# A change to a kernel

A Trainium2 kernel in raw Bass. Each change is traced through the code before it is run; then its result is given, and at the end why.

## The inputs

From the reference program:

~~~python
kernel_name = 'mk_xattn_ffn_d1_seqx_r8_259e78'
~~~

The reference program's inputs, by name, type and shape:

~~~text
x: float32 [4, 512, 128]
ctx_1024: float32 [4, 32, 128]
L0_xattn_Wq: float32 [128, 128]
L0_xattn_Wkv: float32 [128, 256]
L0_xattn_Wout: float32 [128, 128]
L0_xattn_bout: float32 [128]
L0_ffn_slot_query: float32 [1, 16, 128]
L0_ffn_d_Wq: float32 [128, 128]
L0_ffn_d_Wk: float32 [128, 128]
L0_ffn_d_Wv: float32 [128, 128]
L0_ffn_d_Wo: float32 [128, 128]
L0_ffn_d_bq: float32 [128]
L0_ffn_d_bk: float32 [128]
L0_ffn_d_bv: float32 [128]
L0_ffn_d_bo: float32 [128]
L0_ffn_c_Wq: float32 [128, 128]
L0_ffn_c_Wk: float32 [128, 128]
L0_ffn_c_Wv: float32 [128, 128]
L0_ffn_c_Wo: float32 [128, 128]
L0_ffn_c_bq: float32 [128]
L0_ffn_c_bk: float32 [128]
L0_ffn_c_bv: float32 [128]
L0_ffn_c_bo: float32 [128]
L0_ffn_e_ln_g: float32 [16, 128]
L0_ffn_e_ln_b: float32 [16, 128]
L0_ffn_e_W1: float32 [16, 128, 512]
L0_ffn_e_b1: float32 [16, 512]
L0_ffn_e_Wg: float32 [16, 128, 512]
L0_ffn_e_bg: float32 [16, 512]
L0_ffn_e_W2: float32 [16, 512, 128]
L0_ffn_e_b2: float32 [16, 128]
~~~

## The kernel

This version passes the check below. Parts that the changes do not touch are left out, as marked.

~~~python
from contextlib import ExitStack
import concourse.bass as bass
from concourse import mybir
F32 = mybir.dt.float32
BF16 = mybir.dt.bfloat16
ALU = mybir.AluOpType
ACT = mybir.ActivationFunctionType
AX = mybir.AxisListType
P = 128
B = 4
T = 512
NT = T // P
D = 128
H = 16
DH = D // H
MEM = 32
KEYS = MEM + T
S = 16
# ... lines 19 to 21 left out
SCALE = DH ** -0.5
BIG = -1.0e30
HG = 4
NGB = H // HG
NGROUPS = B * NGB
LEAD = 2
TICKS = 14
UNITS = 11
Q_TERMS = [0, 0, 1, 1, 2, 0]
K_TERMS = [0, 1, 0, 1, 0, 2]
SHIFT_ROW = 2 * DH * len(Q_TERMS)
SLOTS = NGROUPS + 2
A_STATS, A_RSTD, A_NORM, A_T, A_Q, A_K, A_V, A_VM = 0, 2, 4, 7, 9, 13, 28, 30
A_END = A_VM + 3
# ... lines 36 to 41 left out
READ = 1
# ... lines 43 to 45 left out
    slot, tick = slot + tick // TICKS, tick % TICKS
# ... lines 47 to 49 left out
    slot, tick = slot + tick // TICKS, tick % TICKS
    at = slot - NGB - 1
    return (at // NGB, at % NGB * TICKS + tick) if at >= 0 and at // NGB < B - 1 else (None, -1)
PROJ_USES = {A_T: "xnT", A_Q: "q", A_K: "k", A_V: "v", A_VM: "vmem"}
def count_uses():
    first = ["ctxT", "kmem"] + [(0, n) for n in PROJ_USES.values()]
    second = []
    for slot in range(-LEAD, SLOTS):
# ... lines 58 to 74 left out
    one = {P_ATT: "att", P_OUT: "out", P_T: "xn2T", P_QC: "qc", P_KD: "kd", P_VD: "vd", P_SUM: "sum"}
    return [(b, one[n])] if n in one else []
# ... lines 77 to 82 stand in the diff
            return ctx.enter_context(nc.sbuf_tensor(name, shape, dt))
# ... lines 84 to 87 left out
        score_bank = [ps(f"score_bank{n}", [P, 512]) for n in range(3)]
        scoreT_bank = [ps(f"scoreT_bank{n}", [P, 512]) for n in range(2)]
        pv_bank = ps("pv_bank", [P, 512])
        area0 = ps("area0", [P, 512])
        area1 = ps("area1", [P, 512])
        x = sb("x", [P, B, NT, D])
        xn = sb("xn", [P, NT, D])
        xnT = sb("xnT", [P, T])
        ctx_in = sb("ctx_in", [P, D])
        ctxT = sb("ctxT", [P, B, HG, MEM])
        wq_cols = sb("wq_cols", [P, D])
        wk_cols = sb("wk_cols", [P, D])
# ... lines 100 to 103 left out
        cw = {n: sb(f"cw_{n}", [P, D]) for n in "qkvo"}
# ... lines 105 to 114 left out
        ident = sb("ident", [P, P])
# ... lines 116 to 120 left out
        zero_rows = sb("zero_rows", [4 * H // 2, T], BF16)
# ... lines 122 to 127 left out
        mhalf = sb("mhalf", [P, NT])
# ... lines 129 to 133 left out
        kp = sb("kp", [P, 3, KEYS], BF16)
        kmem = sb("kmem", [P, 3, B * MEM], BF16)
        res = sb("res", [P, T])
        resk = sb("resk", [P, T])
        q_stack = [sb(f"q_stack{n}", [P, H // 2, T], BF16) for n in range(2)]
# ... lines 139 to 165 left out
        k0 = k_stack[0][:, :, :].rearrange("p h n -> p (h n)").bitcast(F32)
        k1 = k_stack[1][:, :, :].rearrange("p h n -> p (h n)").bitcast(F32)
        q0 = q_stack[0][:, :, :].rearrange("p h n -> p (h n)").bitcast(F32)
# ... lines 169 to 176 left out
        b1_rows = oT[:, :, :]
        bg_rows = q1.rearrange("p (g n) -> p g n", g=NGB)
        hT = probs[0][:, 8, :].rearrange("p (e c) -> p e c", c=32)
        uvT = [probs[0][:, 9, :], probs[0][:, 10, :]]
        ub = [probs[1][:, 8, :], probs[1][:, 9, :]]
        gb = [probs[1][:, 10, :], res[:, :]]
        uv = [resk[:, :], qp[:, 0:2, :].rearrange("p a n -> p (a n)").bitcast(F32)]
        ysb = xn[:, :, :].rearrange("p t d -> p (t d)")
# ... lines 185 to 190 stand in the diff
        o_mv = sb("o_mv", [B * S, 2])
        h_rows = sb("h_rows", [B * S, D])
        o2T = sb("o2T", [P, B, S])
        kcT = sb("kcT", [P, B, S])
        vcT = sb("vcT", [P, B, S])
# ... lines 196 to 202 stand in the diff
        names = ("x_in0 x_in1 attn_w_in ctx_in_sem slot_w_in late_w_in bout_in rows_in w1_in wg_in w2_in b1_in out_done consts pool_const "
                 "stats_done rstd_done vare_done norm_done area0_filled area0_drained area1_filled "
                 "q_first k_first res_done q_second q_third mem_copied kmem_part v_ready scores_ready scores_reduced max_chain "
                 "scoreT_ready exp_done diag_done pv_done oT_copied shift_row slotq_done qd_done "
# ... lines 207 to 213 stand in the diff
         q_first, k_first, res_done, q_second, q_third, mem_copied, kmem_part, v_ready, scores_ready, scores_reduced,
         max_chain, scoreT_ready, exp_done, diag_done, pv_done, oT_copied, shift_row, slotq_done, qd_done,
# ... lines 216 to 222 stand in the diff
        k_stacked = [sem(f"k_stacked{b}") for b in range(B)]
# ... lines 224 to 227 left out
        NK_DMA = 16 * (2 * len(K_TERMS))
# ... lines 229 to 231 left out
        def unit_of_scores(group, k):
# ... lines 233 to 238 stand in the diff
            k = 0 if name[0] < B - 1 else (n - AREA1[(B - 1, "tok", 0)]) % len(finish_banks)
            bank_of[name], previous[name] = finish_banks[k], last_in.get(k)
# ... lines 241 to 251 left out
        def _(sp):
# ... lines 253 to 256 left out
            def stack_q(b, part):
                for t in range(len(Q_TERMS)):
                    if Q_TERMS[t] == part:
                        sp.dma_start(q_stack[b % 2][2 * DH * t:2 * DH * (t + 1), :, :],
                                     qp[:, part, :]).then_inc(q_stacked[b], 16)
            def stack_k(b, part):
                for t in range(len(K_TERMS)):
                    if K_TERMS[t] == part:
                        for g in range(2):
# ... lines 266 to 303 stand in the diff
                if slot == -1:
# ... lines 305 to 308 left out
                    sp.dma_start(db["q"][:, :], i["L0_ffn_d_bq"].rearrange("(d o) -> d o", o=1)).then_inc(slot_w_in, 16)
# ... lines 310 to 317 stand in the diff
                            sp.dma_start(dw[n][:, :], i[f"L0_ffn_d_W{n}"]).then_inc(late_w_in, 16)
                        sp.dma_start(cw[n][:, :], i[f"L0_ffn_c_W{n}"]).then_inc(late_w_in, 16)
# ... lines 320 to 342 left out
            for dst, name in ((bg_rows, "L0_ffn_e_bg"), (b1_rows, "L0_ffn_e_b1")):
                if name == "L0_ffn_e_b1":
                    sp.wait_ge(pv_done, NGROUPS)
# ... lines 346 to 348 left out
                for jj in range(HG):
# ... lines 350 to 356 stand in the diff
            for n in range(2):
                sp.wait_ge(out_sent[n], 16 * B)
        @block.gpsimd
        def _(pool):
# ... lines 361 to 369 left out
            def rstd_of(n, done_stats, v, mvs, r, s_v, s_r):
# ... lines 371 to 373 left out
                nc.gpsimd.tensor_tensor(r, v, mhalf[:, :], ALU.pow).then_inc(s_r, 1)
            def cut(n, parts, left, s_stacked):
                if s_stacked is not None:
                    pool.wait_ge(s_stacked[0], s_stacked[1])
                pool.wait_ge(q_second, n + 1)
                nc.gpsimd.tensor_tensor(parts[2], left, parts[1], ALU.subtract).then_inc(q_third, 1)
            def cut_q(b):
# ... lines 381 to 389 stand in the diff
                pool.wait_ge(exp_done, UNITS * group + (4, 8, 10)[n])
# ... lines 391 to 396 left out
            def add_row(n, b, row, normalised):
                pool.wait_ge(normalised, b + 1)
                xb = x[:, b, :, :]
                nc.gpsimd.tensor_tensor(xb, xb, row[:, :].unsqueeze(1).broadcast_to([P, NT, D]),
                                        ALU.add).then_inc(n, 1)
# ... lines 402 to 415 stand in the diff
            const(nc.gpsimd.affine_select(out=head_of[:, :], in_=head_of[:, :], compare_op=ALU.is_ge, fill=0.0,
                                          base=DH - 1, pattern=[[DH, H]], channel_multiplier=-1))
# ... lines 418 to 461 left out
            nc.gpsimd.tensor_scalar(vare[0:B * S, 0:1], o_mv[:, 1:2], EPS, None, ALU.add).then_inc(o_pool, 1)
            pool.wait_ge(o_pool, 2)
            nc.gpsimd.tensor_tensor(rstd[0:B * S, 0:1], vare[0:B * S, 0:1], mhalf[0:B * S, 0:1],
                                    ALU.pow).then_inc(o_pool, 1)
            pool.wait_ge(kcT_copied, 2)
            for b in range(B):
# ... lines 468 to 481 stand in the diff
            for dst, src in ((wq_cols, wq[:, :]), (wk_cols, wkv[:, 0:D])):
                src = src.rearrange("k (s g d) -> k g d s", s=H // 2, g=2)
                for g in range(2):
                    nc.scalar.activation(dst[:, 64 * g:64 * (g + 1)].rearrange("k (d s) -> k d s", d=DH),
                                         src[:, g, :, :], ACT.Copy).then_inc(cols_done, 1)
            act.wait_ge(area0_filled, AREA0["ctxT"] + 1)
# ... lines 488 to 490 left out
            nc.scalar.activation(kmem[:, 0, :], area0[:, 0:P], ACT.Copy).then_inc(kmem_part, 1)
            def slot_queries():
                act.wait_ge(area0_filled, AREA0["slotT"] + 1)
                nc.scalar.activation(slotsT[:, :], area0[:, 0:S], ACT.Copy).then_inc(area0_drained, 1)
                act.wait_ge(area0_filled, AREA0["slotq"] + 1)
                nc.scalar.activation(qdT[:, :], area0[:, 0:S], ACT.Identity,
                                     bias=db["q"][:, 0:1]).then_inc(area0_drained, 1)
# ... lines 498 to 504 stand in the diff
                        act.wait_ge(q_stacked[b - 1], NQ_DMA[b - 1])
                    nc.scalar.activation(qp[:, 0, :], area0[:, :], ACT.Copy).then_inc(q_first, 1)
                if step == A_Q + 3:
                    act.wait_ge(res_done, 2 * b + 1)
                    nc.scalar.activation(qp[:, 1, :], res[:, :], ACT.Copy).then_inc(q_second, 1)
                if step == A_K + READ:
# ... lines 511 to 517 stand in the diff
                if step == A_V + READ:
                    act.wait_ge(area0_filled, AREA0[(b, "v")] + 1)
                    if b < 2:
                        act.wait_ge(consts, (2, 4)[b])
# ... lines 522 to 528 stand in the diff
                if uses:
                    act_waits, bank = AREA1[uses[0]] + 1, bank_of[uses[0]]
                if n == P_ATT:
                    act.wait_ge(area1_filled, act_waits)
                    nc.scalar.activation(attT[:, :], bank[:, :], ACT.Copy).then_inc(attT_done, 1)
# ... lines 534 to 548 left out
                if n - 1 in P_SD:
                    c = P_SD.index(n - 1)
                    bank = bank_of[(b, "sd", c)]
# ... lines 552 to 557 left out
            def exp_unit(group, u):
# ... lines 559 to 562 left out
                nc.scalar.activation(probs[group % 2][:, u, :], scoreT_bank[m % 2][:, :], ACT.Exp,
                                     scale=SCALE).then_inc(exp_done, 1)
# ... lines 565 to 572 left out
            for slot in range(-LEAD, SLOTS):
                for tick in range(TICKS):
# ... lines 575 to 581 left out
                    if b is not None:
                        project(b, n)
                    b, n = finish_step(slot, tick - READ)
                    if b is not None:
# ... lines 586 to 591 stand in the diff
                                 ACT.Copy).then_inc(hT_copied, 1)
            nc.scalar.activation(o_T[:, :], area1[:, B * S:2 * B * S], ACT.Copy).then_inc(hT_copied, 1)
            def copy_uvT(g):
                act.wait_ge(uvT_ready, g + 1)
# ... lines 596 to 610 stand in the diff
                                 bias=cb["v"][:, 0:1]).then_inc(kcT_copied, 1)
            for c in range(2):
                act.wait_ge(vo_ready, c + 1)
                nc.scalar.activation(vo[:, 2 * c:2 * c + 2, :, :].rearrange("p b c d -> p (b c d)"),
# ... lines 615 to 631 stand in the diff
            shift_bank = area0[:, :].bitcast(BF16)
            def use0(name):
                if AREA0[name]:
                    pe.wait_ge(area0_drained, AREA0[name])
# ... lines 636 to 644 left out
            def slot_queries():
                pe.wait_ge(slot_w_in, 16 * 4)
                use0("slotT")
                nc.tensor.transpose(area0[:, 0:S], slots[:, :], ident[0:S, 0:S]).then_inc(area0_filled, 1)
                use0("slotq")
                nc.tensor.matmul(area0[:, 0:S], dw["q"][:, :], slotsT[:, :], start=True,
# ... lines 651 to 674 stand in the diff
                tile, heads = unit_of_scores(group, k)
                if k == 0 and gl == 0:
                    pe.wait_ge(q_stacked[b], NQ_DMA[b])
                    pe.wait_ge(k_stacked[b], NK_DMA)
                    if b < 2:
                        pe.wait_ge(stack_init, 32 * (b + 1))
# ... lines 681 to 686 stand in the diff
                q, keys = q_stack[b % 2], k_stack[b % 2]
                cols = scores_cols(tile)
                first = True
                def masked(h, t, at, lo, hi):
# ... lines 691 to 693 left out
                    first = False
# ... lines 695 to 711 left out
            def scoreT_unit(group, u):
# ... lines 713 to 718 left out
                bank = scoreT_bank[m % 2]
# ... lines 720 to 758 left out
            def finish(b, n):
                for name in finish_uses(b, n):
                    use1(name)
                    bank = bank_of[name]
# ... lines 763 to 842 left out
            nc.tensor.matmul(area0[0:B * S, 0:D], adT[:, :, :].rearrange("p b s -> p (b s)"), dw["o"][:, :],
                             start=True, stop=True).then_inc(oh_ready, 1)
            pe.wait_ge(o_chain, 7)
# ... lines 846 to 861 stand in the diff
                pe.wait_ge(uv_done, g + 1)
                if g >= 2:
                    pe.wait_ge(uvT_copied, g - 1)
                for c in range(FC):
                    mm = nc.tensor.transpose(scoreT_bank[g % 2][:, P * c:P * (c + 1)], uv[g % 2][:, c::FC], ident[:, :])
                mm.then_inc(uvT_ready, 1)
            def down(g):
# ... lines 869 to 901 stand in the diff
                if pair >= 3:
                    pe.wait_ge(c_shifted, pair - 2)
                for r in range(2):
                    t = 2 * half + r
# ... lines 906 to 908 left out
            def c_transpose(pair):
# ... lines 910 to 912 left out
                for c in range(4):
                    mm = nc.tensor.transpose(scoreT_bank[pair % 2][:, P * c:P * (c + 1)],
                                             c_prob[pair % 2][:, P * c:P * (c + 1)], ident[:, :])
                mm.then_inc(c_transposed, 1)
            def c_mix(pair):
                b, half = divmod(pair, 2)
# ... lines 919 to 925 stand in the diff
                                              c_probT[pair % 2][:, P * (2 * r + c):P * (2 * r + c + 1)],
                                              vo[:, b, c, :], start=(c == 0), stop=(c == 1))
                mm.then_inc(c_mixed, 1)
# ... lines 929 to 946 left out
        def _(dve):
            U32 = mybir.dt.uint32
# ... lines 949 to 964 left out
            def values_ones(n):
                for j in range(HG):
                    nc.vector.memset(v_mem[n][32 * j:32 * j + 32, :, 32 * j + DH:32 * j + DH + 1], 1.0).then_inc(ones_set, 1)
                nc.vector.memset(v_aug[n][:, :, :, DH:DH + 1], 1.0).then_inc(consts, 1)
            def project(b, step):
                if step == A_STATS:
                    dve.wait_ge(x_in0 if b == 0 else x_in1, 16 if b == 0 else 16 * (B - 1))
                    norm_stats(b, x[:, b, :, :], stats, mv, stats_done, tile_stats)
                if step == A_NORM:
                    if b:
                        dve.wait_ge(area0_filled, AREA0[(b - 1, "xnT")] + 1)
                    normalise(b, x[:, b, :, :], xn, mv, rstd, rstd_done, norm_done)
                if step == A_Q + 2:
                    dve.wait_ge(q_first, b + 1)
                    if b:
                        dve.wait_ge(q_third, 2 * b - 1)
                    nc.vector.tensor_tensor(res[:, :], area0[:, :], qp[:, 0, :], ALU.subtract).then_inc(res_done, 1)
                    dve.wait_ge(res_done, 2 * b + 1)
                    dve.sem_inc(area0_drained, 1)
                if step == A_K + 2:
# ... lines 985 to 991 stand in the diff
                    dve.wait_ge(area0_filled, AREA0[(b, "vmem")] + 1)
                    dve.wait_ge(ones_set, HG * (1 + (b > 0)))
                    if b >= 2:
                        dve.wait_ge(pv_done, NGB * (b - 1))
                    for j in range(HG):
# ... lines 997 to 1003 stand in the diff
                tile, heads = unit_of_scores(group, k)
                dve.wait_ge(scores_ready, n + 1)
                bank = score_bank[n % 3]
# ... lines 1007 to 1039 left out
            def finish(b, n):
                for name in finish_uses(b, n):
                    filled, bank = AREA1[name] + 1, bank_of[name]
# ... lines 1043 to 1071 left out
                if n in P_PV:
# ... lines 1073 to 1077 left out
                    nc.vector.scalar_tensor_tensor(
                        out=od[:, c, :].rearrange("p (h d) -> p h d", h=H),
                        in0=bank[:, 0:D].rearrange("p (h d) -> p h d", h=H), scalar=sd_r[:, c:c + 1],
                        in1=slot_head[:, c, :].unsqueeze(2).broadcast_to([P, H, DH]),
                        op0=ALU.mult, op1=ALU.mult).then_inc(od_done, 1)
                if n == P_SUM:
                    dve.wait_ge(area1_filled, filled)
# ... lines 1085 to 1101 stand in the diff
                    if slot + LEAD < NGROUPS:
                        reduce_unit(slot + LEAD, tick)
                    if tick == MAX_TICK and slot > -LEAD and slot - 1 + LEAD < NGROUPS:
# ... lines 1105 to 1107 left out
                    if (slot, tick) == (-1, 12):
                        nc.vector.memset(q1[SHIFT_ROW:P, :].bitcast(U32), 0).then_inc(q_zeroed, 1)
                        nc.vector.memset(v_mem[1][:, :, :], 0.0).then_inc(v_zero, 1)
                        nc.vector.memset(zero_rows[:, :], 0.0).then_inc(consts, 1)
                        dve.wait_ge(v_zero, 2)
                        values_ones(1)
                    b, n = projection_step(slot, tick)
                    if b is not None:
                        project(b, n)
# ... lines 1117 to 1126 stand in the diff
            dve.wait_ge(o_chain, 1)
# ... lines 1128 to 1134 left out
            nc.vector.tensor_tensor(h_rows[:, :], h_rows[:, :], ln_g[:, :], ALU.mult).then_inc(o_chain, 1)
# ... lines 1136 to 1148 stand in the diff
                if g >= 2:
                    dve.wait_ge(uvT_ready, g - 1)
                nc.vector.tensor_tensor(uv[g % 2], ub[g % 2], gb[g % 2], ALU.mult).then_inc(uv_done, 1)
            for g in range(NGB):
# ... lines 1153 to 1165 stand in the diff
            dve.wait_ge(kcT_copied, 1)
# ... lines 1167 to 1170 left out
            def c_shift(pair):
                bank = score_bank[pair % 3][:, :].rearrange("p (a s) -> p a s", s=S)
                m = c_max[pair % 2]
# ... lines 1174 to 1189 stand in the diff
            def c_result(pair):
# ... lines 1191 to 1211 stand in the diff
       "L0_ffn_c_bv", "L0_ffn_c_bo", "L0_ffn_e_ln_g", "L0_ffn_e_ln_b", "L0_ffn_e_W1", "L0_ffn_e_b1", "L0_ffn_e_Wg",
# ... lines 1213 to 1227 left out
~~~

## The check

Each version is built for the chip and then run in the instruction-level simulator with its race detector on. The run must end, and the outputs must be finite and agree with the reference within bounds. A version can fail by a data race, a semaphore race, a deadlock, NaN or inf, wrong values, a read of memory that it has not written, or a refusal by the build. The simulator fills memory that was never written with NaN and refuses most reads of bytes that still belong to an earlier tile.

## Change 1, to the kernel above

~~~diff
--- before.py
+++ after.py
@@ -77,6 +77,7 @@
 AREA0, AREA1 = count_uses()
 CAUSAL_MADE = 6
 CONSTS_MADE = CAUSAL_MADE + 7 + P // S
+POOL_PAIRS = 2 * B - 2
 def program(nc, i, out):
     with ExitStack() as ctx:
         def sb(name, shape, dt=F32):
@@ -185,6 +186,7 @@
         kc_heads = pd[:, :, :].rearrange("p c n -> p (c n)").rearrange("p (b h s) -> p b h s", b=B, h=H)
         vc_heads = pdT[:, :, :].rearrange("p c n -> p (c n)").rearrange("p (b h s) -> p b h s", b=B, h=H)
         vo = k0[:, 0:1024].rearrange("p (b c d) -> p b c d", b=B, c=2)
+        table_probe = sb("table_probe", [P, 1])
         o_rows = sb("o_rows", [B * S, D])
         o_T = sb("o_T", [P, B * S])
         o_stats = sb("o_stats", [B * S, 6])
@@ -196,7 +198,7 @@
         c_max = [sb(f"c_max{n}", [P, 2 * H]) for n in range(2)]
         c_sum = [sb(f"c_sum{n}", [P, 2 * H]) for n in range(2)]
         oT_flat = oT[:, :, :]
-        c_exp = [oT_flat[:, 0, :], oT_flat[:, 1, :]]
+        c_exp = [oT_flat[:, 0, :], oT_flat[:, 1, :], k0[:, 1024:1536]]
         c_prob = [oT_flat[:, 2, :], oT_flat[:, 3, :]]
         c_probT = [xnT[:, :], kdT[:, :]]
         y = vd[:, :, :].rearrange("p (a t) d -> p a t d", a=2)
@@ -207,7 +209,7 @@
                  "x_plus stats2_done rstd2_done vare2_done norm2_done rden_done sd_chain sd_exp od_done sum_copied "
                  "o_chain o_pool hT_copied hT_zeroed oh_ready kzero_done x_b tile_stats tile_stats2 v_zero ones_set q_zeroed sd_recip att_done attT_done x_added xn2T_done qc_done kdT_done vd_done pdT_done ad_done c_summing cols_done up_ready silu_in silu_done uv_done uvT_ready uvT_copied y_ready y_copied "
                  "yT_ready o2_done kcT_ready kcT_copied kheads_done vheads_done vo_ready vo_copied c_scored c_reduced c_shifted "
-                 "c_exped c_summed c_normed c_transposed c_copied c_mixed y_done").split()
+                 "c_exped c_summed c_normed c_transposed c_copied c_mixed mix_copied last_y_done y_done").split()
         s = {n: sem(n) for n in names}
         (x_in0, x_in1, attn_w_in, ctx_in_sem, slot_w_in, late_w_in, bout_in, rows_in, w1_in, wg_in, w2_in, b1_in, out_done, consts, pool_const,
          stats_done, rstd_done, vare_done, norm_done, area0_filled, area0_drained, area1_filled,
@@ -216,7 +218,7 @@
          x_plus, stats2_done, rstd2_done, vare2_done, norm2_done, rden_done, sd_chain, sd_exp, od_done, sum_copied,
          o_chain, o_pool, hT_copied, hT_zeroed, oh_ready, kzero_done, x_b, tile_stats, tile_stats2, v_zero, ones_set, q_zeroed, sd_recip, att_done, attT_done, x_added, xn2T_done, qc_done, kdT_done, vd_done, pdT_done, ad_done, c_summing, cols_done, up_ready, silu_in, silu_done, uv_done, uvT_ready, uvT_copied, y_ready, y_copied,
          yT_ready, o2_done, kcT_ready, kcT_copied, kheads_done, vheads_done, vo_ready, vo_copied, c_scored, c_reduced,
-         c_shifted, c_exped, c_summed, c_normed, c_transposed, c_copied, c_mixed, y_done) = (s[n] for n in names)
+         c_shifted, c_exped, c_summed, c_normed, c_transposed, c_copied, c_mixed, mix_copied, last_y_done, y_done) = (s[n] for n in names)
         out_sent = [sem(f"out_sent{n}") for n in range(2)]
         stack_init = sem("stack_init")
         q_stacked = [sem(f"q_stacked{b}") for b in range(B)]
@@ -233,6 +235,9 @@
             return SCORE_UNITS[k]
         def scores_cols(tile):
             return min(MEM + P * (tile + 1), 512)
+        def projection_bank(b, name):
+            first = {"xnT": scoreT_bank[0], "k": score_bank[0], "v": score_bank[1], "vmem": score_bank[2]}
+            return first.get(name, area0) if b == 0 else area0
         finish_banks = [area1, *score_bank, *scoreT_bank]
         bank_of, previous, last_in = {}, {}, {}
         for name, n in AREA1.items():
@@ -266,38 +271,33 @@
                             row = 2 * DH * t + DH * g
                             sp.dma_start(k_stack[b % 2][row:row + DH, g::2, :],
                                          kp[64 * g:64 * (g + 1), part, :]).then_inc(k_stacked[b], 16)
-            def stack_queries(b):
-                if b >= 2:
-                    sp.wait_ge(scoreT_ready, UNITS * NGB * (b - 1))
-                    sp.wait_ge(consts, 4)
-                    sp.dma_start(q_stack[b % 2][SHIFT_ROW:SHIFT_ROW + 4, :, :], zero_rows[:, :]).then_inc(q_stacked[b], 16)
-                sp.wait_ge(q_first, b + 1)
-                stack_q(b, 0)
-                sp.wait_ge(q_second, 2 * b + 1)
-                stack_q(b, 1)
-                sp.wait_ge(q_third, 2 * b + 1)
-                stack_q(b, 2)
-            def stack_keys(b):
-                sp.wait_ge(mem_copied, b + 1)
-                sp.wait_ge(k_first, b + 1)
+            def stack_sequence(b):
                 if b < 2:
                     sp.wait_ge(kzero_done, 2 * (b + 1))
                     sp.wait_ge(consts, 1)
                     for g in range(2):
                         sp.dma_start(k_stack[b][SHIFT_ROW + 2 * g:SHIFT_ROW + 2 * g + 2, g::2, :],
                                      one_rows[:, :]).then_inc(stack_init, 16)
-                stack_k(b, 0)
-                sp.wait_ge(q_second, 2 * b + 2)
-                stack_k(b, 1)
-                sp.wait_ge(q_third, 2 * b + 2)
-                stack_k(b, 2)
+                else:
+                    sp.wait_ge(scoreT_ready, UNITS * NGB * (b - 1))
+                    sp.wait_ge(consts, 4)
+                    sp.dma_start(q_stack[b % 2][SHIFT_ROW:SHIFT_ROW + 4, :, :], zero_rows[:, :]).then_inc(q_stacked[b], 16)
+                for part, (s_q, n_q, s_k, n_k) in enumerate((
+                        (q_first, b + 1, k_first, b + 1),
+                        (q_second, 2 * b + 1, q_second, 2 * b + 2),
+                        (q_third, 2 * b + 1, q_third, 2 * b + 2))):
+                    sp.wait_ge(s_q, n_q)
+                    stack_q(b, part)
+                    if part == 0:
+                        sp.wait_ge(mem_copied, b + 1)
+                    sp.wait_ge(s_k, n_k)
+                    stack_k(b, part)
             def shift_rows(group):
                 sp.wait_ge(area0_drained, AREA0[("shift", group)] + 1)
                 b, gl = divmod(group, NGB)
                 sp.dma_start(q_stack[b % 2][SHIFT_ROW:SHIFT_ROW + 4, 2 * gl:2 * gl + 2, :],
                              shiftT[group % 2][:, :]).then_inc(shift_in[group % 2], 16)
-            stack_queries(0)
-            stack_keys(0)
+            stack_sequence(0)
             for b in range(1, B):
                 sp.dma_start(x[:, b, :, :], i["x"][b].rearrange("(t p) d -> p t d", p=P)).then_inc(x_in1, 16)
             for slot in range(-LEAD, NGROUPS):
@@ -310,8 +310,7 @@
                 if slot > -LEAD and slot - 1 + LEAD < NGROUPS:
                     shift_rows(slot - 1 + LEAD)
                 if slot % NGB == 0 and slot // NGB + 1 < B:
-                    stack_queries(slot // NGB + 1)
-                    stack_keys(slot // NGB + 1)
+                    stack_sequence(slot // NGB + 1)
                 if slot == 2:
                     for n in "qkvo":
                         if n != "q":
@@ -350,7 +349,10 @@
                     src = i[name].rearrange("(g j) f -> j g f", j=HG)[jj].partition_broadcast(32)
                     sp.dma_start(dst[32 * jj:32 * jj + 32, :, :], src).then_inc(b1_in, 16)
             for pair in range(2 * B):
-                sp.wait_ge(y_done, pair + 1)
+                if pair < POOL_PAIRS:
+                    sp.wait_ge(y_done, pair + 1)
+                else:
+                    sp.wait_ge(last_y_done, pair - POOL_PAIRS + 1)
                 b, half = divmod(pair, 2)
                 dst = out[b].rearrange("(h t p) d -> h p t d", h=2, p=P)[half]
                 sp.dma_start(dst, y[:, pair % 2, :, :]).then_inc(out_sent[pair % 2], 16)
@@ -381,9 +383,14 @@
                 cut(2 * b, (None, qp[:, 1, :], qp[:, 2, :]), res[:, :],
                     (q_stacked[b - 1], NQ_DMA[b - 1]) if b else None)
             def cut_k(b):
+                if b:
+                    copy_memory(b)
                 stacked = (k_stacked[b - 1], NK_DMA) if b else None
                 cut(2 * b + 1, (None, kp[:, 1, MEM:], kp[:, 2, MEM:]), resk[:, :], stacked)
-                pool.wait_ge(kmem_part, 3)
+            def copy_memory(b):
+                pool.wait_ge(kmem_part, 4)
+                if b:
+                    pool.wait_ge(k_stacked[b - 1], NK_DMA)
                 nc.gpsimd.tensor_copy(kp[:, :, 0:MEM], kmem[:, :, MEM * b:MEM * (b + 1)]).then_inc(mem_copied, 1)
             def diagonal(group, n):
                 pr = probs[group % 2]
@@ -402,14 +409,15 @@
             zeros = k0.bitcast(mybir.dt.uint32)
             nc.gpsimd.memset(zeros[:, zeros.shape[1] // 2:], 0).then_inc(kzero_done, 1)
             rstd_of(0, stats_done, vare[:, :], mv[:, :, 1], rstd[:, :], vare_done, rstd_done)
-            cut_q(0)
-            cut_k(0)
             const(nc.gpsimd.tensor_copy(identb[:, :], ident[:, :]))
             const(nc.gpsimd.memset(causal[:, :], 0.0))
             const(nc.gpsimd.affine_select(out=causal[:, :], in_=causal[:, :], compare_op=ALU.is_ge, fill=BIG,
                                           base=0, pattern=[[-1, P]], channel_multiplier=1))
             assert made[0] == CAUSAL_MADE
+            copy_memory(0)
             nc.gpsimd.memset(k1.bitcast(mybir.dt.uint32), 0).then_inc(kzero_done, 2)
+            cut_q(0)
+            cut_k(0)
             const(nc.gpsimd.memset(head_of[:, :], 1.0))
             const(nc.gpsimd.affine_select(out=head_of[:, :], in_=head_of[:, :], compare_op=ALU.is_ge, fill=0.0,
                                           base=0, pattern=[[-DH, H]], channel_multiplier=1))
@@ -468,14 +476,23 @@
                 nc.gpsimd.tensor_tensor(vc_heads[:, b, :, :], vcT[:, b, :].unsqueeze(1).broadcast_to([P, H, S]),
                                         head_of[:, :].unsqueeze(2).broadcast_to([P, H, S]),
                                         ALU.mult).then_inc(vheads_done, 1)
+            def add_residual(pair):
+                b, half = divmod(pair, 2)
+                pool.wait_ge(mix_copied, pair + 1)
+                yp = y[:, pair % 2, :, :]
+                nc.gpsimd.tensor_tensor(yp, yp, x[:, b, 2 * half:2 * half + 2, :], ALU.add).then_inc(y_done, 1)
             for pair in range(2 * B):
+                if 0 <= pair - 3 < POOL_PAIRS:
+                    add_residual(pair - 3)
                 pool.wait_ge(c_summed, pair + 1)
                 if pair >= 2:
                     pool.wait_ge(c_transposed, pair - 1)
                 nc.gpsimd.tensor_tensor(c_prob[pair % 2].rearrange("p (a s) -> p a s", s=S),
-                                        c_exp[pair % 2].rearrange("p (a s) -> p a s", s=S),
+                                        c_exp[pair % 3].rearrange("p (a s) -> p a s", s=S),
                                         c_sum[pair % 2][:, :].unsqueeze(2).broadcast_to([P, 2 * H, S]),
                                         ALU.mult).then_inc(c_normed, 1)
+            for pair in range(2 * B - 3, POOL_PAIRS):
+                add_residual(pair)
         @block.scalar
         def _(act):
             act.wait_ge(attn_w_in, 32)
@@ -498,7 +515,7 @@
             def project(b, step):
                 if step == A_T + READ:
                     act.wait_ge(area0_filled, AREA0[(b, "xnT")] + 1)
-                    nc.scalar.activation(xnT[:, :], area0[:, :], ACT.Copy).then_inc(area0_drained, 1)
+                    nc.scalar.activation(xnT[:, :], projection_bank(b, "xnT")[:, :], ACT.Copy).then_inc(area0_drained, 1)
                 if step == A_Q + READ:
                     act.wait_ge(area0_filled, AREA0[(b, "q")] + 1)
                     if b:
@@ -511,7 +528,7 @@
                     act.wait_ge(area0_filled, AREA0[(b, "k")] + 1)
                     if b:
                         act.wait_ge(k_stacked[b - 1], NK_DMA)
-                    nc.scalar.activation(kp[:, 0, MEM:], area0[:, :], ACT.Copy).then_inc(k_first, 1)
+                    nc.scalar.activation(kp[:, 0, MEM:], projection_bank(b, "k")[:, :], ACT.Copy).then_inc(k_first, 1)
                 if step == A_K + 3:
                     act.wait_ge(res_done, 2 * b + 2)
                     nc.scalar.activation(kp[:, 1, MEM:], resk[:, :], ACT.Copy).then_inc(q_second, 1)
@@ -522,7 +539,7 @@
                     if b >= 2:
                         act.wait_ge(pv_done, NGB * (b - 1))
                     nc.scalar.activation(v_aug[b % 2][:, :, :, 0:DH],
-                                         area0[:, :].rearrange("p (t h d) -> p t h d", t=NT, d=DH),
+                                         projection_bank(b, "v")[:, :].rearrange("p (t h d) -> p t h d", t=NT, d=DH),
                                          ACT.Copy).then_inc(area0_drained, 1)
             def finish(b, n):
                 uses = finish_uses(b, n)
@@ -586,6 +603,8 @@
                         finish(b, n)
             for n in range(P_END):
                 finish(B - 1, n)
+            act.wait_ge(pool_const, 1)
+            nc.scalar.activation(table_probe[:, :], mhalf[:, 0:1], ACT.Silu)
             act.wait_ge(oh_ready, 2)
             act.wait_ge(hT_zeroed, 1)
             nc.scalar.activation(hT[:, :, 0:B], area1[:, 0:B * S].rearrange("p (b e) -> p e b", b=B),
@@ -596,15 +615,17 @@
                 if g >= 2:
                     act.wait_ge(y_ready, g - 1)
                 nc.scalar.activation(uvT[g % 2], scoreT_bank[g % 2][:, :], ACT.Copy).then_inc(uvT_copied, 1)
-            for g in range(NGB):
-                for k in range(2):
-                    act.wait_ge(silu_in, 2 * g + k + 1)
-                    t = (ub, gb)[k][g % 2]
-                    nc.scalar.activation(t, t, ACT.Silu).then_inc(silu_done, 1)
-                if g >= 1:
-                    copy_uvT(g - 1)
+            def silu(n):
+                act.wait_ge(silu_in, n + 1)
+                t = (ub, gb)[n % 2][n // 2 % 2]
+                nc.scalar.activation(t, t, ACT.Silu).then_inc(silu_done, 1)
+            for n in range(2 * NGB):
+                silu(n)
+                if n >= 3 and n % 2:
+                    copy_uvT((n - 3) // 2)
             copy_uvT(NGB - 1)
-            act.wait_ge(kcT_ready, 2)
+            nc.scalar.activation(table_probe[:, :], mhalf[:, 0:1], ACT.Exp)
+            act.wait_ge(kcT_ready, 1)
             nc.scalar.activation(kcT[:, :, :].rearrange("p b s -> p (b s)"), area0[:, 0:B * S], ACT.Identity,
                                  bias=cb["k"][:, 0:1]).then_inc(kcT_copied, 1)
             nc.scalar.activation(vcT[:, :, :].rearrange("p b s -> p (b s)"), area0[:, B * S:2 * B * S], ACT.Identity,
@@ -615,17 +636,27 @@
                                      (area1, pv_bank)[c][:, :], ACT.Copy).then_inc(vo_copied, 1)
             def c_exponentiate(pair):
                 act.wait_ge(c_shifted, pair + 1)
-                nc.scalar.activation(c_exp[pair % 2], c_exp[pair % 2], ACT.Exp, scale=SCALE).then_inc(c_exped, 1)
+                nc.scalar.activation(c_exp[pair % 3], c_exp[pair % 3], ACT.Exp, scale=SCALE).then_inc(c_exped, 1)
             def c_copy(pair):
                 act.wait_ge(c_transposed, pair + 1)
                 if pair >= 2:
                     act.wait_ge(c_mixed, pair - 1)
                 nc.scalar.activation(c_probT[pair % 2], scoreT_bank[pair % 2][:, :], ACT.Copy).then_inc(c_copied, 1)
+            def mix_copy(pair):
+                act.wait_ge(c_mixed, pair + 1)
+                if pair >= 2:
+                    act.wait_ge(out_sent[pair % 2], 16 * (pair // 2))
+                nc.scalar.activation(y[:, pair % 2, :, :].rearrange("p t d -> p (t d)"),
+                                     (area0, area1)[pair % 2][:, 0:2 * D], ACT.Copy).then_inc(mix_copied, 1)
             for pair in range(2 * B):
                 c_exponentiate(pair)
+                if 0 <= pair - 3 < POOL_PAIRS:
+                    mix_copy(pair - 3)
                 if pair:
                     c_copy(pair - 1)
             c_copy(2 * B - 1)
+            for pair in range(2 * B - 3, POOL_PAIRS):
+                mix_copy(pair)
         @block.tensor
         def _(pe):
             wv = wkv[:, D:2 * D]
@@ -651,24 +682,26 @@
                                  stop=True).then_inc(area0_filled, 1)
             def project(b, step):
                 if step in PROJ_USES:
-                    use0((b, PROJ_USES[step]))
+                    bank = projection_bank(b, PROJ_USES[step])
+                    if bank is area0:
+                        use0((b, PROJ_USES[step]))
                 if step == A_T:
                     pe.wait_ge(norm_done, b + 1)
                     for t in range(NT):
-                        mm = nc.tensor.transpose(area0[:, P * t:P * (t + 1)], xn[:, t, :], ident[:, :])
+                        mm = nc.tensor.transpose(bank[:, P * t:P * (t + 1)], xn[:, t, :], ident[:, :])
                     mm.then_inc(area0_filled, 1)
                 if step == A_Q:
-                    nc.tensor.matmul(area0[:, :], wq_cols[:, :], xnT[:, :], start=True, stop=True).then_inc(area0_filled, 1)
+                    nc.tensor.matmul(bank[:, :], wq_cols[:, :], xnT[:, :], start=True, stop=True).then_inc(area0_filled, 1)
                 if step == A_K:
-                    nc.tensor.matmul(area0[:, :], wk_cols[:, :], xnT[:, :], start=True, stop=True).then_inc(area0_filled, 1)
+                    nc.tensor.matmul(bank[:, :], wk_cols[:, :], xnT[:, :], start=True, stop=True).then_inc(area0_filled, 1)
                 if step == A_V:
                     for t in range(NT):
-                        mm = nc.tensor.matmul(area0[:, P * t:P * (t + 1)], xnT[:, P * t:P * (t + 1)], wv,
+                        mm = nc.tensor.matmul(bank[:, P * t:P * (t + 1)], xnT[:, P * t:P * (t + 1)], wv,
                                               start=True, stop=True)
                     mm.then_inc(area0_filled, 1)
                 if step == A_VM:
                     mem = ctxT[:, b, :, :].rearrange("p j m -> p (j m)")
-                    nc.tensor.matmul(area0[:, 0:D], mem, wv, start=True, stop=True).then_inc(area0_filled, 1)
+                    nc.tensor.matmul(bank[:, 0:D], mem, wv, start=True, stop=True).then_inc(area0_filled, 1)
             def score_unit(group, k):
                 n = TICKS * group + k
                 b, gl = divmod(group, NGB)
@@ -681,6 +714,7 @@
                         pe.wait_ge(q_zeroed, b + 1)
                     if b == 0:
                         pe.wait_ge(pool_const, CAUSAL_MADE)
+                        pe.wait_ge(area0_drained, AREA0[(0, "vmem")] + 1)
                 if n >= 3:
                     pe.wait_ge(scores_reduced, n - 2)
                 bank = score_bank[n % 3]
@@ -846,16 +880,18 @@
             nc.tensor.transpose(area1[:, 0:B * S], h_rows[:, :], ident[0:B * S, 0:B * S])
             nc.tensor.transpose(area1[:, B * S:2 * B * S], o_rows[:, :], ident[0:B * S, 0:B * S]).then_inc(oh_ready, 1)
             pe.wait_ge(hT_copied, 1)
-            up_banks = score_bank + [area0]
+            up_banks = [*score_bank, area0, area1]
             def up(g, k):
                 n = 2 * g + k
                 if n == 0:
                     pe.wait_ge(w1_in, 16 * S)
                     pe.wait_ge(wg_in, 16 * S)
+                if n == 4:
+                    pe.wait_ge(hT_copied, 2)
                 if n >= len(up_banks):
                     pe.wait_ge(silu_in, n - len(up_banks) + 1)
                 for j in range(HG):
-                    mm = nc.tensor.matmul(up_banks[n % 4][32 * j:32 * j + 32, :], hT[:, HG * g + j, :],
+                    mm = nc.tensor.matmul(up_banks[n % len(up_banks)][32 * j:32 * j + 32, :], hT[:, HG * g + j, :],
                                           (w1, wg)[k][HG * g + j], start=True, stop=True)
                 mm.then_inc(up_ready, 1)
             def turn(g):
@@ -869,33 +905,45 @@
                 pe.wait_ge(uvT_copied, g + 1)
                 if g == 0:
                     pe.wait_ge(w2_in, 16 * S)
+                if g == 1:
+                    pe.wait_ge(silu_in, 4)
+                if g >= 2:
+                    pe.wait_ge(y_copied, g - 1)
                 for c in range(FC):
                     for j in range(HG):
                         e = HG * g + j
-                        mm = nc.tensor.matmul(pv_bank[32 * j:32 * j + 32, D * g:D * (g + 1)],
+                        mm = nc.tensor.matmul((pv_bank, area0)[g % 2][32 * j:32 * j + 32, 0:D],
                                               uvT[g % 2][:, P * c + 32 * j:P * c + 32 * j + 32],
                                               w2[e][:, c, :], start=(c == 0), stop=(c == FC - 1),
                                               skip_group_check=True)
                 mm.then_inc(y_ready, 1)
-            for g in range(NGB):
-                up(g, 0)
-                up(g, 1)
-                if g >= 1:
-                    turn(g - 1)
-                if g >= 2:
-                    down(g - 2)
-            turn(NGB - 1)
-            down(NGB - 2)
-            down(NGB - 1)
-            pe.wait_ge(y_copied, 1)
-            pe.wait_ge(hT_copied, 2)
-            for g in range(NGB):
-                mm = nc.tensor.transpose(area1[:, P * g:P * (g + 1)], ysb[:, P * g:P * (g + 1)], ident[:, :])
-            mm.then_inc(yT_ready, 1)
+            def turn_y(g):
+                pe.wait_ge(y_copied, g + 1)
+                if g == 0:
+                    pe.wait_ge(silu_in, 5)
+                nc.tensor.transpose(area1[:, P * g:P * (g + 1)], ysb[:, P * g:P * (g + 1)],
+                                    ident[:, :]).then_inc(yT_ready, 1)
+            for g, k in ((0, 0), (0, 1), (1, 0), (1, 1), (2, 0)):
+                up(g, k)
+            turn(0)
+            up(2, 1)
+            down(0)
+            turn(1)
+            up(3, 0)
+            down(1)
+            up(3, 1)
+            turn(2)
+            turn_y(0)
+            down(2)
+            turn_y(1)
+            turn(3)
+            turn_y(2)
+            down(3)
+            turn_y(3)
             pe.wait_ge(o2_done, 1)
             o2 = o2T[:, :, :].rearrange("p b s -> p (b s)")
             nc.tensor.matmul(area0[:, 0:B * S], cw["k"][:, :], o2, start=True, stop=True)
-            nc.tensor.matmul(area0[:, B * S:2 * B * S], cw["v"][:, :], o2, start=True, stop=True).then_inc(kcT_ready, 2)
+            nc.tensor.matmul(area0[:, B * S:2 * B * S], cw["v"][:, :], o2, start=True, stop=True).then_inc(kcT_ready, 1)
             def c_scores(pair):
                 b, half = divmod(pair, 2)
                 pe.wait_ge(kheads_done, b + 1)
@@ -919,7 +967,7 @@
                 pe.wait_ge(c_copied, pair + 1)
                 pe.wait_ge(vo_copied, 2)
                 if pair >= 2:
-                    pe.wait_ge(y_done, pair - 1)
+                    pe.wait_ge(mix_copied, pair - 1)
                 for r in range(2):
                     for c in range(2):
                         mm = nc.tensor.matmul((area0, area1)[pair % 2][:, D * r:D * (r + 1)],
@@ -985,7 +1033,7 @@
                     dve.wait_ge(k_first, b + 1)
                     if b:
                         dve.wait_ge(q_third, 2 * b)
-                    nc.vector.tensor_tensor(resk[:, :], area0[:, :], kp[:, 0, MEM:], ALU.subtract).then_inc(res_done, 1)
+                    nc.vector.tensor_tensor(resk[:, :], projection_bank(b, "k")[:, :], kp[:, 0, MEM:], ALU.subtract).then_inc(res_done, 1)
                     dve.wait_ge(res_done, 2 * b + 2)
                     dve.sem_inc(area0_drained, 1)
                 if step == A_VM + READ:
@@ -997,7 +1045,7 @@
                         rows = slice(32 * j, 32 * j + 32)
                         ins = nc.vector.tensor_copy(
                             v_mem[b % 2][rows, :, 32 * j:32 * j + DH],
-                            area0[rows, 0:D].rearrange("p (g j d) -> p g j d", g=NGB, j=HG)[:, :, j, :])
+                            projection_bank(b, "vmem")[rows, 0:D].rearrange("p (g j d) -> p g j d", g=NGB, j=HG)[:, :, j, :])
                     ins.then_inc(area0_drained, 1)
             def reduce_unit(group, k):
                 n = TICKS * group + k
@@ -1085,17 +1133,20 @@
                     nc.vector.tensor_scalar(adT[:, b, :], bank[:, 0:S], db["v"][:, 0:1], None,
                                             ALU.add).then_inc(ad_done, 1)
             project(0, A_STATS)
-            nc.vector.memset(q0[SHIFT_ROW:P, :].bitcast(U32), 0).then_inc(q_zeroed, 1)
             nc.vector.memset(v_mem[0][:, :, :], 0.0).then_inc(v_zero, 1)
-            dve.wait_ge(v_zero, 1)
-            values_ones(0)
+            project(0, A_NORM)
             dve.wait_ge(kmem_part, 1)
             nc.vector.tensor_tensor(resk[:, 0:P], area0[:, 0:P], kmem[:, 0, :], ALU.subtract).then_inc(kmem_part, 1)
             dve.wait_ge(kmem_part, 2)
-            nc.vector.tensor_copy(kmem[:, 1, :], resk[:, 0:P]).then_inc(area0_drained, 1)
-            dve.wait_ge(area0_drained, AREA0["kmem"] + 1)
+            dve.sem_inc(area0_drained, 1)
+            nc.vector.tensor_copy(kmem[:, 1, :], resk[:, 0:P]).then_inc(kmem_part, 1)
+            dve.wait_ge(kmem_part, 3)
             nc.vector.tensor_tensor(kmem[:, 2, :], resk[:, 0:P], kmem[:, 1, :], ALU.subtract).then_inc(kmem_part, 1)
-            for step in range(A_STATS + 1, A_END):
+            nc.vector.memset(q0[SHIFT_ROW:P, :].bitcast(U32), 0).then_inc(q_zeroed, 1)
+            dve.wait_ge(v_zero, 1)
+            values_ones(0)
+            dve.wait_ge(kmem_part, 4)
+            for step in range(A_NORM + 1, A_END):
                 project(0, step)
             for slot in range(-LEAD, SLOTS):
                 for tick in range(TICKS):
@@ -1117,10 +1168,10 @@
                     b, n = finish_step(slot, tick - READ)
                     if b is not None:
                         finish(b, n)
+            dve.wait_ge(pv_done, NGROUPS - 1)
+            nc.vector.memset(hT, 0.0).then_inc(hT_zeroed, 1)
             for n in range(P_END):
                 finish(B - 1, n)
-            dve.wait_ge(scoreT_ready, UNITS * NGROUPS)
-            nc.vector.memset(hT, 0.0).then_inc(hT_zeroed, 1)
             dve.wait_ge(oh_ready, 1)
             dve.wait_ge(o_pool, 1)
             nc.vector.tensor_tensor(o_rows[:, :], area0[0:B * S, 0:D], slot_rows[:, :], ALU.add).then_inc(o_chain, 1)
@@ -1136,13 +1187,13 @@
             dve.wait_ge(o_chain, 5)
             nc.vector.tensor_tensor(h_rows[:, :], h_rows[:, :], ln_b[:, :], ALU.add).then_inc(o_chain, 1)
             nc.vector.tensor_tensor(o_rows[:, :], o_rows[:, :], b2_rows[:, :], ALU.add).then_inc(o_chain, 1)
-            up_banks = score_bank + [area0]
+            up_banks = [*score_bank, area0, area1]
             def add_bias(g, k):
                 n = 2 * g + k
                 if n == 0:
                     dve.wait_ge(b1_in, 16 * 2 * HG)
                 dve.wait_ge(up_ready, n + 1)
-                nc.vector.tensor_tensor((ub, gb)[k][g % 2], up_banks[n % 4][:, :], (b1_rows, bg_rows)[k][:, g, :],
+                nc.vector.tensor_tensor((ub, gb)[k][g % 2], up_banks[n % len(up_banks)][:, :], (b1_rows, bg_rows)[k][:, g, :],
                                         ALU.add).then_inc(silu_in, 1)
             def times(g):
                 dve.wait_ge(silu_done, 2 * g + 2)
@@ -1153,13 +1204,14 @@
                 if g >= 2:
                     dve.wait_ge(uv_done, g - 1)
                 add_bias(g, 0)
-                add_bias(g, 1)
                 if g:
                     times(g - 1)
+                add_bias(g, 1)
             times(NGB - 1)
-            dve.wait_ge(y_ready, NGB)
-            nc.vector.tensor_copy(ysb, pv_bank[:, :]).then_inc(y_copied, 1)
-            dve.wait_ge(yT_ready, 1)
+            for g in range(NGB):
+                dve.wait_ge(y_ready, g + 1)
+                nc.vector.tensor_copy(ysb[:, P * g:P * (g + 1)], (pv_bank, area0)[g % 2][:, 0:P]).then_inc(y_copied, 1)
+            dve.wait_ge(yT_ready, NGB)
             nc.vector.tensor_tensor(o2T[:, :, :].rearrange("p b (g j) -> p b g j", g=NGB),
                                     area1[:, :].rearrange("p (g j r) -> p r g j", g=NGB, j=HG)[:, 0:B, :, :],
                                     o_T[:, :].rearrange("p (b g j) -> p b g j", b=B, g=NGB), ALU.add).then_inc(o2_done, 1)
@@ -1174,16 +1226,16 @@
                 dve.wait_ge(c_scored, pair + 1)
                 nc.vector.tensor_reduce(m[:, :], bank, AX.X, ALU.max).then_inc(c_reduced, 1)
                 dve.wait_ge(c_reduced, pair + 1)
-                if pair >= 2:
-                    dve.wait_ge(c_normed, pair - 1)
-                nc.vector.tensor_tensor(c_exp[pair % 2].rearrange("p (a s) -> p a s", s=S), bank,
+                if pair >= 3:
+                    dve.wait_ge(c_normed, pair - 2)
+                nc.vector.tensor_tensor(c_exp[pair % 3].rearrange("p (a s) -> p a s", s=S), bank,
                                         m[:, :].unsqueeze(2).broadcast_to([P, 2 * H, S]),
                                         ALU.subtract).then_inc(c_shifted, 1)
             def c_sums(pair):
                 dve.wait_ge(c_exped, pair + 1)
                 if pair >= 2:
                     dve.wait_ge(c_normed, pair - 1)
-                nc.vector.tensor_reduce(c_sum[pair % 2][:, :], c_exp[pair % 2].rearrange("p (a s) -> p a s", s=S),
+                nc.vector.tensor_reduce(c_sum[pair % 2][:, :], c_exp[pair % 3].rearrange("p (a s) -> p a s", s=S),
                                         AX.X, ALU.add).then_inc(c_summing, 1)
                 dve.wait_ge(c_summing, pair + 1)
                 nc.vector.reciprocal(c_sum[pair % 2][:, :], c_sum[pair % 2][:, :]).then_inc(c_summed, 1)
@@ -1191,21 +1243,18 @@
                 b, half = divmod(pair, 2)
                 dve.wait_ge(c_mixed, pair + 1)
                 dve.wait_ge(x_plus, b + 1)
-                if pair >= 2:
-                    dve.wait_ge(out_sent[pair % 2], 16 * (pair // 2))
+                dve.wait_ge(out_sent[pair % 2], 16 * (pair // 2))
                 nc.vector.tensor_tensor(y[:, pair % 2, :, :].rearrange("p t d -> p (t d)"),
                                         (area0, area1)[pair % 2][:, 0:2 * D],
                                         x[:, b, 2 * half:2 * half + 2, :].rearrange("p t d -> p (t d)"),
-                                        ALU.add).then_inc(y_done, 1)
+                                        ALU.add).then_inc(last_y_done, 1)
             c_shift(0)
             for pair in range(2 * B):
                 if pair + 1 < 2 * B:
                     c_shift(pair + 1)
                 c_sums(pair)
-                if pair >= 2:
-                    c_result(pair - 2)
-            c_result(2 * B - 2)
-            c_result(2 * B - 1)
+            for pair in range(POOL_PAIRS, 2 * B):
+                c_result(pair)
 INS = ["x", "ctx_1024", "L0_xattn_Wq", "L0_xattn_Wkv", "L0_xattn_Wout", "L0_xattn_bout", "L0_ffn_slot_query",
        "L0_ffn_d_Wq", "L0_ffn_d_Wk", "L0_ffn_d_Wv", "L0_ffn_d_Wo", "L0_ffn_d_bq", "L0_ffn_d_bk", "L0_ffn_d_bv",
        "L0_ffn_d_bo", "L0_ffn_c_Wq", "L0_ffn_c_Wk", "L0_ffn_c_Wv", "L0_ffn_c_Wo", "L0_ffn_c_bq", "L0_ffn_c_bk",
~~~

### Trace

1. The diff, hunk by hunk.
- `POOL_PAIRS = 6`; new `table_probe`; `c_exp` gets a third buffer, `k0[:, 1024:1536]`.
- New semaphores `mix_copied` and `last_y_done`, placed alike in the name string and the tuple.
- `projection_bank`: for b = 0, xnT goes to `scoreT_bank[0]` and k, v, vmem to `score_bank[0..2]`; q stays in `area0`.
- SP: `stack_sequence` interleaves q and k parts. The output loop waits on `y_done` or `last_y_done`.
- Pool: `copy_memory` is split out, the k1 memset moves ahead of the cuts, and `add_residual` is new.
- ACT: two probes, a `silu(n)` order, `kcT_ready` 1, `mix_copy`.
- PE: five up banks, `down` alternating `pv_bank` and `area0`, `turn_y` per g, a new schedule, and `c_mix` on `mix_copied`.
- DVE: reordered preamble, earlier hT memset, per-g y copies, `c_exp` mod 3, and `c_result` only for pairs 6 and 7.

2. `area0_drained`. The first uses are ctxT 0, kmem 1, xnT 2, q 3, k 4, v 5, vmem 6. For b = 0 only q still calls `use0`, waiting for 3. Can another increment stand in for a missing one? The q, k, v and vmem drains need matmuls that PE issues after q's wait, so 3 means ctxT, kmem and xnT. The kmem transfer waits for 1 before xnT is filled. The next `area0` user waits for at least 7, which needs all seven. ACT's v drain and DVE's k drain may swap, but no wait lies between 4 and 6. The old DVE wait for `AREA0["kmem"] + 1`, which xnT's drain could have met in the new order, with xnT outside `area0` and normalised earlier, is gone; `kmem_part` 3 replaces it.

3. Borrowed banks. Does a score matmul overwrite one too soon? At group 0, k = 0, PE executes `pe.wait_ge(area0_drained, AREA0[(0, "vmem")] + 1)`, which is 7. The k drain follows `k_first` and `res_done`, so both readers of `score_bank[0]` are finished. All later score and scoreT work follows that wait on PE.

4. `kmem_part` now runs ACT 1, DVE 2, 3, 4. `area0` is released after 2, when ACT's copy and DVE's subtraction have both read it. Pool waits for 4. DVE waits for 4 before later writes of `resk`. The early `normalise` waits for `rstd_done`, which Pool issues before `copy_memory(0)`, so there is no cycle. Step `A_RSTD` has no printed DVE work, and the loop resumes at `A_NORM + 1`.

5. `kp[:, :, 0:MEM]` for b > 0 is written before the cut. The wait that went with the old position is restored by `pool.wait_ge(k_stacked[b - 1], NK_DMA)`. SP asks for `mem_copied` before the first k part. Could SP and Pool block each other? Pool's copy for b needs only stacking b-1, already issued, and the cuts need ACT's `q_second`, which needs stacking b-1 too. The old q-stack reuse wait on `scoreT_ready` still leads for b >= 2, ahead of every DMA.

6. `kzero_done` for b = 0 waits for 2, while k1 adds 2. The other first increment lies in left-out lines. The k1 memset was already free to run before that SP wait, and it now follows `kmem_part` 4. If the unseen half is in a preamble of DVE or ACT, it precedes that chain.

7. The hT memset. hT lies in `probs[0]`, whose last group is 14. `pv_done` of 15 means group 14 has been consumed, and group 15 uses `probs[1]`.

8. Probes. They read `mhalf` after `pool_const` 1; which constant is first is left out, though `rstd_of(0)` uses `mhalf` early. The two writes of `table_probe` are on ACT, with semaphore-linked stages (`hT_copied` to PE and back) between them. `table_probe` itself holds one word per partition.

9. Up stage, n = 0 to 7. Banks are s0, s1, s2, area0, area1, s0, s1, s2. n = 4 waits `hT_copied` 2, the o_T read of `area1`. n = 5, 6, 7 wait `silu_in` 1, 2, 3, the readers of s0, s1, s2. `down(1)` into `area0` waits `silu_in` 4. `down(2)` and `down(3)` wait `y_copied` 1 and 2. `turn_y(0)` into `area1` waits `silu_in` 5.

10. Is there a cycle? DVE: biases 0, 1, 2, times 0, bias 3, bias 4, times 1, bias 5, bias 6, times 2, bias 7, times 3, then the y copies. ACT: silu 0-3, copy 0, silu 4-5, copy 1, silu 6-7, copies 2 and 3. PE `turn(0)` needs times 0, hence up 2, already issued. `down(1)` needs copy 1, hence silu 5 and up 5, issued. `turn(2)` needs times 2: silu 5, bias 6 and up 6, issued. `turn_y(0)` needs y copy 0, after times 3, which needs silu 7, up 7 and `uvT_ready` 2; all precede it. `down(2)` needs copy 2, given by `turn(2)`. `turn(3)`, `turn_y(2)`, `down(3)` and `turn_y(3)` then follow. The chain closes.

11. `yT_ready` reaches 4 and DVE waits for 4. The kcT matmuls write `area0` after `o2_done`, which follows the last y copy. `kcT_ready` is 1 on both printed sides.

12. `c_exp` mod 3. `c_shift(p)` overwrites pair p-3 and waits `c_normed` p-2, exactly that reader. k0 has 16*544/2 = 4352 words, vo ends at 1024 and the new slice at 1536. Other names on k0 are in left-out lines. `c_sum` keeps its own wait for `c_normed` p-1.

13. Mix. `c_mix(7)` waits `mix_copied` 6, pair 5; `c_mix(6)` waits 5. ACT copies pairs 0 to 4 in the loop and 5 after `c_copy(7)`. At ACT p = 3, `mix_copy(0)` needs `c_copied` 1, made at p = 1. Middle trip p = 5: `mix_copy(2)` needs `out_sent[0]` 16, hence Pool's `add_residual(0)` at Pool pair 3, which needs only `mix_copied` 1. Pairs 6 and 7 on DVE wait `out_sent` 48, after pairs 4 and 5. The final 64 is reached.

14. `add_residual` dropped DVE's `x_plus` wait. Who wrote x? The printed `add_row` is on Pool and increments the semaphore it is given; its calls are left out. If those are the `x_plus` writes, each Q7 core reads back its own 16 partitions, so the Trainium skill's warning on the GPSIMD page about another core's partitions is not met. Many later Pool operations, with waits on `o_pool` and on consumers of `c_normed`, also stand between. PSUM is read by ACT, not Pool, so the operands are legal.

15. Weighing. No printed line shows a fault. The riskiest new access is `add_residual`'s read of x without `x_plus`, closed by Pool's own `o_pool` waits after the adds and by `mix_copied`. Next is the reuse of score banks for b = 0, closed by the wait for 7. The forecast is a pass, with remaining doubt in hidden k0 aliases and the strictness of the race detector.

Verdict before the run: it passes the check (chance of passing: 77 in 100).

### Result

The version passed the check.

## Why change 1 passed

A near version failed with a data race:

~~~text
PsumBankConflict: PSUM bank conflict (core 0): PE WRITE(pv_bank) and the earlier DVE READ(pv_bank) both use PSUM bank 5, partitions 0-31, and nothing orders them: the earlier instruction is DVE instruction #554 and engine PE is only synchronized with DVE instructions through #553.
Prior Instruction I-4919 : DVE TensorCopy wait:S[y_ready]>=2 out=[dt.float32@xn_set+128:[[512, 128], [1, 128]]] in=[dt.float32@pv_bank_set+128:[[512, 128], [1, 128]]]  update:S[y_copied]++1
[cut]
~~~

From that version to this one:

~~~diff
--- before.py
+++ after.py
@@ -629,5 +629,4 @@
             nc.scalar.activation(kcT[:, :, :].rearrange("p b s -> p (b s)"), area0[:, 0:B * S], ACT.Identity,
                                  bias=cb["k"][:, 0:1]).then_inc(kcT_copied, 1)
-            act.wait_ge(kcT_ready, 2)
             nc.scalar.activation(vcT[:, :, :].rearrange("p b s -> p (b s)"), area0[:, B * S:2 * B * S], ACT.Identity,
                                  bias=cb["v"][:, 0:1]).then_inc(kcT_copied, 1)
@@ -907,8 +906,12 @@
                 if g == 0:
                     pe.wait_ge(w2_in, 16 * S)
+                if g == 1:
+                    pe.wait_ge(silu_in, 4)
+                if g >= 2:
+                    pe.wait_ge(y_copied, g - 1)
                 for c in range(FC):
                     for j in range(HG):
                         e = HG * g + j
-                        mm = nc.tensor.matmul(pv_bank[32 * j:32 * j + 32, D * g:D * (g + 1)],
+                        mm = nc.tensor.matmul((pv_bank, area0)[g % 2][32 * j:32 * j + 32, 0:D],
                                               uvT[g % 2][:, P * c + 32 * j:P * c + 32 * j + 32],
                                               w2[e][:, c, :], start=(c == 0), stop=(c == FC - 1),
@@ -940,5 +943,5 @@
             pe.wait_ge(o2_done, 1)
             o2 = o2T[:, :, :].rearrange("p b s -> p (b s)")
-            nc.tensor.matmul(area0[:, 0:B * S], cw["k"][:, :], o2, start=True, stop=True).then_inc(kcT_ready, 1)
+            nc.tensor.matmul(area0[:, 0:B * S], cw["k"][:, :], o2, start=True, stop=True)
             nc.tensor.matmul(area0[:, B * S:2 * B * S], cw["v"][:, :], o2, start=True, stop=True).then_inc(kcT_ready, 1)
             def c_scores(pair):
@@ -1208,5 +1211,5 @@
             for g in range(NGB):
                 dve.wait_ge(y_ready, g + 1)
-                nc.vector.tensor_copy(ysb[:, P * g:P * (g + 1)], pv_bank[:, P * g:P * (g + 1)]).then_inc(y_copied, 1)
+                nc.vector.tensor_copy(ysb[:, P * g:P * (g + 1)], (pv_bank, area0)[g % 2][:, 0:P]).then_inc(y_copied, 1)
             dve.wait_ge(yT_ready, NGB)
             nc.vector.tensor_tensor(o2T[:, :, :].rearrange("p b (g j) -> p b g j", g=NGB),
~~~

The easiest place to break was the y evacuation, which now runs per g while `down` is still writing.

In the near version every `down(g)` wrote `pv_bank` at columns `D * g`. PE's order is `turn_y(0)`, `down(2)`, `turn_y(1)`. `turn_y(0)` waits for `y_copied` 1, so PE knows of the g = 0 copy, which fits DVE #553 in the message. The cited read waits for `y_ready` 2, which makes it the g = 1 copy, #554. The PE write is therefore very likely `down(2)`. Its columns differ from those read, but the bank is the same.

The rule comes from the message and also from the Trainium skill's PSUM page: engines must be ordered by bank × quadrant, and disjoint columns still collide.

The passing version writes `(pv_bank, area0)[g % 2]` and waits `pe.wait_ge(y_copied, g - 1)`.
- `down(2)` reuses `pv_bank` after copy 0, while copy 1 reads `area0`.
- `down(3)` reuses `area0` after `y_copied` 2.
- `down(1)` enters `area0` after `pe.wait_ge(silu_in, 4)`, past the read of up bank n = 3.

The `kcT_ready` edits do not touch this pair.

The trace in hindsight. The forecast was right. Step 9 touched the deciding place: "`down(2)` and `down(3)` wait `y_copied` 1 and 2" is enough only because `down` alternates banks. In the near version PE already had `y_copied` 1 from `turn_y(0)` before `down(2)`, so the move of g = 1 to `area0` is what removes this fault. It did not spell out that disjoint columns of one bank would still collide. Step 10's queue walk recounts correctly.



Steps 6, 8, 12 and 14 rested partly on left-out lines: the other `kzero_done` increment, the order of constants, other names on k0, and the `add_row` calls. For step 14, a stronger link is partly printed: `mix_copied` 1 lies behind `c_transposed`, and so behind a full-width Pool product if the left-out lines of `c_transpose` wait for `c_normed`. That product comes later than the adds if they are `add_row` calls in the left-out Pool lines before it. The pass settles these doubts for the simulator; nothing was run on a chip.

To carry over. When one bulk PSUM copy is split into per-group copies that overlap later matmuls, check each matmul against every unfinished read of its bank and quadrant, whatever the columns, and find the wait that covers the last such reader.
